# A change to a kernel

A Trainium2 kernel in Tile. Each change is traced through the code before it is run; then its result is given, and at the end why.

## The inputs

From the reference program:

~~~python
kernel_name = 'mk_seq_postln_d1_jaxref_r8_14a54f'
~~~

The reference program's inputs, by name, type and shape:

~~~text
L0_attn_hidden_states: float32 [2, 512, 512]
L0_attn_Wq: float32 [512, 4096]
L0_attn_Wk: float32 [512, 1024]
L0_attn_Wv: float32 [512, 1024]
L0_attn_Wo: float32 [4096, 512]
L0_ffn_W_base: float32 [512, 512]
L0_ffn_b_base: float32 [512]
L0_ffn_W_router: float32 [8, 512]
L0_ffn_b_router: float32 [8]
L0_ffn_lora_A: float32 [8, 512, 16]
L0_ffn_lora_B: float32 [8, 16, 512]
~~~

## The kernel

This version passes the check below.

~~~python
from contextlib import ExitStack, nullcontext
import concourse.bass as bass
import concourse.tile as tile
from concourse import mybir
from concourse.masks import make_identity
from concourse._compat import with_exitstack
F32 = mybir.dt.float32
F32R = mybir.dt.float32r
F16 = mybir.dt.float16
I32 = mybir.dt.int32
AF = mybir.ActivationFunctionType
ALU = mybir.AluOpType
AX = mybir.AxisListType
P = 128
NB, S, HID = 2, 512, 512
NT = S // P
KC = HID // P
NG = 8
HPG = 4
NE, NR = 8, 16
NRAW = 4
NW = 11
NQ = 6
SCALE = float(P) ** -0.5
NEG = -1.0e30
BIG = 3.0e38
EPS = 1e-5
@with_exitstack
def kernel_body(
    ctx: ExitStack,
    tc: tile.TileContext,
    x: bass.AP,
    wq: bass.AP,
    wk: bass.AP,
    wv: bass.AP,
    wo: bass.AP,
    w_base: bass.AP,
    b_base: bass.AP,
    w_router: bass.AP,
    b_router: bass.AP,
    lora_a: bass.AP,
    lora_b: bass.AP,
    out: bass.AP,
):
    nc = tc.nc
    const = ctx.enter_context(tc.tile_pool(name="const", bufs=1))
    sb = ctx.enter_context(tc.tile_pool(name="sb", bufs=1))
    ps = ctx.enter_context(tc.tile_pool(name="ps", bufs=1, space=bass.MemoryType.PSUM))
    x_rows = x.rearrange("b (t p) d -> (b t) p d", p=P)
    out_rows = out.rearrange("b (t p) d -> (b t) p d", p=P)
    warm = const.tile([P, S], mybir.dt.bfloat16, tag="warm", name="warm")
    nc.vector.memset(warm, 0.0)
    wps = ps.tile([P, S], F32, tag="PV", name="wps", bufs=1)
    for j in range(6):
        nc.tensor.matmul(wps, warm[:, :P], warm, start=True, stop=True)
    ident = const.tile([P, P], F32, tag="ident", name="ident")
    make_identity(nc, ident)
    mask = const.tile([P, S], F32, tag="mask", name="mask")
    nc.gpsimd.memset(mask, 0.0)
    nc.gpsimd.affine_select(
        out=mask[:, S - P : S], in_=mask[:, S - P : S], pattern=[[-1, P]],
        compare_op=ALU.is_ge, fill=NEG, base=0, channel_multiplier=1,
    )
    cmh = const.tile([P, 1], F32, tag="cmh", name="cmh")
    nc.gpsimd.memset(cmh, -0.5)
    xT = {}
    acc = {}
    def f(ap):
        return ap.bitcast(F32)
    hist = []
    def sync_load(dst, src):
        with tc.issue_after(hist[-2]) if len(hist) > 1 else nullcontext():
            return nc.sync.dma_start(dst, src)
    def sync_transpose(dst, src):
        hist.append(nc.sync.dma_start_transpose(dst, src).ins)
    def load_raw(src, name):
        raw = sb.tile([P, 512], F32, tag="raw", name=f"raw_{name}", bufs=NRAW)
        view = raw if len(src.shape) == 2 else raw.rearrange("p (a c) -> p a c", a=src.shape[1])
        sync_load(view, src)
        return view
    def split(hi, lo, view, fast=False):
        if fast:
            nc.scalar.copy(hi, view)
        else:
            nc.gpsimd.tensor_scalar(hi, view, 1.0, 1.0, ALU.mult, ALU.mult)
        (nc.vector if fast else nc.gpsimd).tensor_tensor(lo, view, f(hi), ALU.subtract)
    def load_split(hi, lo, src, name):
        split(hi, lo, load_raw(src, name))
    W = {}
    def weight(g, b, j, fast=False):
        name = f"w{g}_{b}_{j}"
        if j < 4:
            c0 = (g * HPG + j) * P
            src = wq[:, c0 : c0 + P]
        elif j < 6:
            src = (wk, wv)[j - 4][:, g * P : (g + 1) * P]
        else:
            r0 = (g * HPG + j - 6) * P
            src = wo[r0 : r0 + P, :]
        if j < 6:
            src = src.rearrange("(c p) d -> p c d", p=P)
        view = load_raw(src, name)
        def finish():
            shape = [P, 2, KC, P] if j < 6 else [P, 2, HID]
            w2 = sb.tile(shape, F32R, tag="w", name=name, bufs=NW)
            split(w2[:, 0], w2[:, 1], view, fast)
            W[(g, b, j)] = w2
        return finish
    def mm3(dst, pairs, first=True, last=True):
        n = len(pairs)
        for j, (a, b) in enumerate(pairs):
            nc.tensor.matmul(dst, a, b, start=first and j == 0, stop=last and j == n - 1)
    def split_psum(hl, psrc):
        nc.scalar.copy(hl[:, 0, :], psrc)
        nc.vector.tensor_tensor(hl[:, 1, :], psrc, f(hl[:, 0, :]), ALU.subtract)
    KT, QT, VT = {}, {}, {}
    def project(dst, g, b, j):
        w2, x2 = W.pop((g, b, j)), xT[b]
        pairs = []
        for c in range(KC):
            xh, xl = x2[:, 0, c, :], x2[:, 1, c, :]
            pairs += [(w2[:, 0, c, :], xh), (w2[:, 0, c, :], xl), (w2[:, 1, c, :], xh)]
        mm3(dst, pairs)
    def proj_k(g, b):
        pk = ps.tile([P, S], F32, tag="pj", name=f"pk{g}_{b}", bufs=2)
        project(pk, g, b, 4)
        k2 = sb.tile([P, 2, S], F32R, tag="K", name=f"k{g}_{b}", bufs=2)
        split_psum(k2, pk)
        kf = sb.tile([P, P], F32, tag="KF", name=f"kf{g}_{b}", bufs=2)
        nc.scalar.copy(kf, pk[:, :P])
        KT[(g, b)] = (k2, kf)
    def proj_q(g, b, h):
        pq = ps.tile([P, S], F32, tag="pj", name=f"pq{g}_{b}_{h}", bufs=2)
        project(pq, g, b, h)
        q2 = sb.tile([P, 2, S - P], F32R, tag="Q", name=f"q{g}_{b}_{h}", bufs=NQ)
        split_psum(q2, pq[:, P:])
        qf = sb.tile([P, P], F32, tag="QF", name=f"qf{g}_{b}_{h}", bufs=NQ)
        nc.scalar.copy(qf, pq[:, :P])
        QT[(g, b, h)] = (q2, qf)
    def proj_v(g, b):
        pv = ps.tile([P, S], F32, tag="pj", name=f"pvp{g}_{b}", bufs=2)
        project(pv, g, b, 5)
        st = sb.tile([P, 4], F32, tag="vst", name=f"vst{g}_{b}", bufs=3)
        nc.vector.tensor_reduce(st[:, 0:1], pv, AX.X, ALU.max, apply_absolute_value=True)
        nc.vector.tensor_scalar(
            st[:, 1:2].bitcast(I32), st[:, 0:1].bitcast(I32), 0x7F800000, None, ALU.bitwise_and
        )
        nc.vector.tensor_scalar(
            st[:, 2:3], st[:, 1:2], 2.0 ** -96, 2.0 ** -14, ALU.max, ALU.mult
        )
        nc.vector.reciprocal(st[:, 3:4], st[:, 2:3])
        nc.vector.tensor_scalar(st[:, 1:2], st[:, 2:3], 2.0 ** -15, None, ALU.mult)
        v2 = sb.tile([P, 2, S], F16, tag="V2", name=f"v2{g}_{b}")
        nc.scalar.activation(v2[:, 0, :], pv, AF.Copy, scale=st[:, 3:4])
        nc.vector.scalar_tensor_tensor(v2[:, 1, :], pv, st[:, 3:4], v2[:, 0, :], ALU.mult, ALU.subtract)
        vt = sb.tile([P, 2 * NT, P], F16, tag="VT", name=f"vt{g}_{b}", bufs=2)
        sync_transpose(vt, v2.rearrange("p a s -> p (a s)"))
        VT[(g, b)] = (vt, st)
    PT = {}
    def unit_a(g, b, i):
        n = P * (i + 1)
        k2, kf = KT[(g, b)]
        phl = sb.tile([P, 2, HPG, n], F16, tag="PHL", name=f"phl{g}_{b}_{i}", bufs=2)
        es = []
        st = sb.tile([P, 4, HPG], F32, tag="ast", name=f"ast{g}_{b}_{i}", bufs=3)
        for h in range(HPG):
            q2, qf = QT[(g, b, h)]
            sc = ps.tile([P, S], F32, tag="S", name=f"s{g}_{b}_{i}_{h}", bufs=4)
            if i == 0:
                mm3(sc[:, :n], [(qf, kf)])
            else:
                qs = slice((i - 1) * P, i * P)
                mm3(sc[:, :n], [
                    (q2[:, 0, qs], k2[:, 0, :n]),
                    (q2[:, 0, qs], k2[:, 1, :n]),
                    (q2[:, 1, qs], k2[:, 0, :n]),
                ])
            nc.vector.tensor_tensor_reduce(
                out=sc[:, :n], in0=sc[:, :n], in1=mask[:, S - n :], scale=-SCALE, scalar=BIG,
                op0=ALU.add, op1=ALU.min, accum_out=st[:, 0, h : h + 1],
            )
            nc.scalar.activation(
                sc[:, :n], sc[:, :n], AF.Exp, bias=st[:, 0, h : h + 1], scale=-1.0, accum_out=st[:, 1, h : h + 1]
            )
            es.append(sc)
            if h % 2 == 0:
                continue
            nc.vector.reciprocal(st[:, 2, h - 1 : h + 1], st[:, 1, h - 1 : h + 1])
            for j in (h - 1, h):
                r15 = st[:, 3, j : j + 1]
                nc.vector.tensor_scalar(r15, st[:, 2, j : j + 1], 32768.0, None, ALU.mult)
                nc.scalar.activation(phl[:, 0, j, :], es[j][:, :n], AF.Copy, scale=r15)
                nc.vector.scalar_tensor_tensor(
                    phl[:, 1, j, :], es[j][:, :n], r15, phl[:, 0, j, :], ALU.mult, ALU.subtract
                )
        pt = sb.tile([P, 2, HPG, i + 1, P], F16, tag="PT", name=f"pt{g}_{b}_{i}", bufs=2)
        sync_transpose(
            pt.rearrange("p a h t q -> p (a h t) q"), phl.rearrange("p a h n -> p (a h n)")
        )
        PT[(g, b, i)] = pt
    OT = {}
    def unit_b(g, b, i):
        vt, st = VT[(g, b)]
        pt = PT.pop((g, b, i))
        pv = ps.tile([P, HPG, P], F32, tag="PV", name=f"pv{g}_{b}_{i}")
        pairs = []
        for kt in range(i + 1):
            vh, vl = vt[:, kt, :], vt[:, NT + kt, :]
            pairs += [(vh, pt[:, 0, :, kt, :]), (vh, pt[:, 1, :, kt, :]), (vl, pt[:, 0, :, kt, :])]
        mm3(pv, pairs)
        o2 = sb.tile([P, 2, HPG, P], F32R, tag="O", name=f"o{g}_{b}_{i}", bufs=2)
        nc.scalar.activation(o2[:, 0], pv, AF.Copy, scale=st[:, 1:2])
        nc.vector.scalar_tensor_tensor(o2[:, 1], pv, st[:, 1:2], f(o2[:, 0]), ALU.mult, ALU.subtract)
        OT[(g, b, i)] = o2
    def unit_c(g, b, i):
        o2 = OT.pop((g, b, i))
        pw = ps.tile([P, HID], F32, tag="wo", name=f"pw{g}_{b}_{i}", bufs=1)
        pairs = []
        for h in range(HPG):
            w2 = W[(g, b, 6 + h)]
            pairs += [(o2[:, 0, h, :], w2[:, 0, :]), (o2[:, 0, h, :], w2[:, 1, :]), (o2[:, 1, h, :], w2[:, 0, :])]
        mm3(pw, pairs)
        a = acc[b * NT + i]
        nc.vector.tensor_tensor(a, a, pw, ALU.add)
    F = {}
    NL = NE * NR + NE
    def ffn_setup():
        base = [sb.tile([P, KC, HID], F32R, tag=f"base{q}", name=f"base{q}") for q in range(2)]
        lar = sb.tile([P, KC, NL], F32, tag="lar", name="lar")
        F["base"], F["lar"] = base, lar
        for ob in range(4):
            raw = sb.tile([P, 512], F32, tag="acc", name=f"rawb{ob}", bufs=8)
            sync_load(raw, w_base[ob * P : (ob + 1) * P, :])
            pt = ps.tile([P, KC, P], F32, tag="pj", name=f"wbt{ob}", bufs=2)
            for c in range(KC):
                nc.tensor.transpose(pt[:, c, :], raw[:, c * P : (c + 1) * P], ident)
            hi, lo = (base[q][:, :, ob * P : (ob + 1) * P] for q in range(2))
            nc.scalar.copy(hi, pt)
            nc.vector.tensor_tensor(lo, pt, f(hi), ALU.subtract)
        raw = sb.tile([P, 512], F32, tag="xf", name="rawr")
        sync_load(raw[:NE, :], w_router)
        pt = ps.tile([P, KC, NE], F32, tag="pj", name="wrt", bufs=2)
        for c in range(KC):
            nc.tensor.transpose(pt[:, c, :], raw[:NE, c * P : (c + 1) * P], ident[:NE, :NE])
        nc.scalar.copy(lar[:, :, NE * NR :], pt)
        for c in range(KC):
            sync_load(
                lar[:, c, : NE * NR].rearrange("p (e r) -> p e r", e=NE),
                lora_a[:, c * P : (c + 1) * P, :].rearrange("e p r -> p e r"),
            )
        lb = sb.tile([P, 2, HID], F32R, tag="lorab", name="lorab")
        load_split(lb[:, 0, :], lb[:, 1, :], lora_b.rearrange("e r o -> (e r) o"), "lorab")
        F["lb"] = lb
        bias = sb.tile([P, HID + NE], F32, tag="ffnbias", name="ffnbias")
        sync_load(bias[:, :HID], b_base.rearrange("(o n) -> o n", o=1).broadcast_to([P, HID]))
        sync_load(bias[:, HID:], b_router.rearrange("(o n) -> o n", o=1).broadcast_to([P, NE]))
        F["bias"] = bias
        kk = sb.tile([P, NE], F32, tag="karr", name="karr")
        for e in range(NE):
            nc.gpsimd.memset(kk[:, e : e + 1], float(e + 1))
        F["k"] = kk
    def behind(engine):
        return tc.issue_after(next(i for i in reversed(nc.cur_bb.bb.instructions) if i.engine == engine))
    def layernorm(dst, src, name, tail):
        st = sb.tile([P, 12], F32, tag="lnst", name=f"ln{name}", bufs=2)
        nc.vector.bn_stats(st[:, 0:6], src)
        nc.vector.bn_aggr(st[:, 6:8], st[:, 0:6])
        nc.vector.tensor_scalar(st[:, 9:10], st[:, 7:8], EPS, None, ALU.add)
        with tc.high_priority():
            nc.gpsimd.tensor_tensor(st[:, 8:9], st[:, 9:10], cmh, ALU.pow)
        yield
        with nullcontext() if tail else behind(mybir.EngineType.DVE):
            nc.vector.tensor_scalar(dst, src, st[:, 6:7], st[:, 8:9], ALU.subtract, ALU.mult)
    def ffn(t, tail):
        base, lar, lb, bias, kk = F["base"], F["lar"], F["lb"], F["bias"], F["k"]
        a = acc[t]
        yield from layernorm(a, a, f"a{t}", tail)
        px = ps.tile([P, KC, P], F32, tag="S" if tail else "wo", name=f"px{t}", bufs=4 if tail else 1)
        for c in range(KC):
            nc.tensor.transpose(px[:, c, :], a[:, c * P : (c + 1) * P], ident)
        xf = sb.tile([P, KC, P], F32, tag="xf", name=f"xf{t}")
        x2 = sb.tile([P, 2, KC, P], F32R, tag="x2", name=f"x2{t}")
        nc.scalar.copy(xf, px)
        nc.scalar.copy(x2[:, 0], px)
        nc.vector.tensor_tensor(x2[:, 1], px, f(x2[:, 0]), ALU.subtract)
        nc.gpsimd.tensor_tensor(a, a, bias[:, :HID], ALU.add)
        yield
        pb = ps.tile([P, NL], F32, tag="S" if tail else "pj", name=f"pb{t}", bufs=4 if tail else 2)
        mm3(pb, [(xf[:, c, :], lar[:, c, :]) for c in range(KC)])
        def base_part():
            pa = ps.tile([P, HID], F32, tag="pj", name=f"pa{t}", bufs=2)
            pairs = []
            for c in range(KC):
                xh, xl = x2[:, 0, c, :], x2[:, 1, c, :]
                pairs += [(xh, base[0][:, c, :]), (xh, base[1][:, c, :]), (xl, base[0][:, c, :])]
            mm3(pa, pairs, last=False)
            return pa
        if tail:
            pa = base_part()
        r = sb.tile([P, 6, NE], F32, tag="rt", name=f"rt{t}", bufs=2)
        s = sb.tile([P, 4], F32, tag="rs", name=f"rs{t}", bufs=2)
        z, zs, zc, sup, tmp, w = (r[:, j, :] for j in range(6))
        nc.vector.tensor_tensor(z, pb[:, NE * NR :], bias[:, HID:], ALU.add)
        nc.vector.max(zs, z)
        nc.vector.tensor_tensor_scan(zc, zs, zs, 0.0, ALU.add, ALU.bypass)
        nc.vector.tensor_tensor(tmp, zs, kk, ALU.mult)
        nc.vector.scalar_tensor_tensor(sup, tmp, 1.0, zc, ALU.add, ALU.is_gt, accum_out=s[:, 0:1])
        nc.vector.scalar_tensor_tensor(tmp, kk, s[:, 0:1], zc, ALU.is_equal, ALU.mult, accum_out=s[:, 1:2])
        nc.vector.reciprocal(s[:, 3:4], s[:, 0:1])
        nc.vector.tensor_scalar(s[:, 2:3], s[:, 1:2], -1.0, s[:, 3:4], ALU.add, ALU.mult)
        nc.vector.tensor_scalar(w, z, s[:, 2:3], 0.0, ALU.subtract, ALU.max)
        hw = sb.tile([P, NE, NR], F32, tag="hw", name=f"hw{t}")
        nc.vector.tensor_tensor(
            hw, pb[:, : NE * NR].rearrange("p (e r) -> p e r", e=NE),
            w.unsqueeze(2).broadcast_to([P, NE, NR]), ALU.mult,
        )
        yield
        ph = ps.tile([P, P], F32, tag="S" if tail else "wo", name=f"phw{t}", bufs=4 if tail else 1)
        nc.tensor.transpose(ph, hw.rearrange("p e r -> p (e r)"), ident)
        h2 = sb.tile([P, 2, P], F32R, tag="h2", name=f"h2{t}")
        split_psum(h2, ph)
        yield
        if not tail:
            pa = base_part()
        mm3(pa, [(h2[:, 0, :], lb[:, 0, :]), (h2[:, 0, :], lb[:, 1, :]), (h2[:, 1, :], lb[:, 0, :])], first=False)
        nc.vector.tensor_tensor(a, a, pa, ALU.add)
        y = sb.tile([P, HID], F32, tag="E", name=f"y{t}", bufs=4)
        yield from layernorm(y, a, f"b{t}", tail)
        nc.sync.dma_start(out_rows[t], y)
        yield
    live = []
    def step_ffn(one=False):
        for gen in live[:1] if one else live[::-1]:
            if next(gen, "end") == "end":
                live.remove(gen)
    def transpose_x(b, t):
        px = ps.tile([P, KC, P], F32, tag=("PV", "pj")[t % 2] if b else "S", name=f"xt{b}_{t}", bufs=1 + t % 2 if b else 4)
        for c in range(KC):
            nc.tensor.transpose(px[:, c, :], acc[b * NT + t][:, c * P : (c + 1) * P], ident)
        hi, lo = (xT[b][:, q, :, t * P : (t + 1) * P] for q in range(2))
        return (
            nc.scalar.copy(hi, px).ins,
            nc.vector.tensor_tensor(lo, px, f(hi), ALU.subtract).ins,
        )
    def load_x(b):
        for t in range(b * NT, b * NT + NT):
            acc[t] = sb.tile([P, HID], F32, tag="acc", name=f"acc{t}", bufs=8)
            if b == 0 and t % 2:
                nc.scalar.dma_start(acc[t], x_rows[t])
            else:
                sync_load(acc[t], x_rows[t])
        xT[b] = sb.tile([P, 2, KC, S], F32R, tag="xT", name=f"xT{b}")
    groups = [(g, b) for b in range(NB) for g in range(NG)]
    units = [(g, b, i if (g, b) != groups[-1] else NT - 1 - i) for g, b in groups for i in range(NT)]
    load_x(0)
    first = [weight(0, 0, 4)]
    first += [weight(0, 0, j, fast=True) for j in (0, 1)]
    first[0]()
    for t in range(NT):
        hi, lo = transpose_x(0, t)
    proj_k(0, 0)
    for j in (2, 3, 5):
        first.append(weight(0, 0, j, fast=True))
    with tc.issue_after(hi), tc.issue_after(lo):
        for h in range(HPG):
            first[1 + h]()
            proj_q(0, 0, h)
        first[5]()
        proj_v(0, 0)
    for j in (6, 7, 8, 9, 4, 0, 1, 5, 2, 3):
        weight(*(groups[0] if j > 5 else groups[1]), j)()
    queue = []
    def advance(new=None):
        while queue:
            queue.pop(0)()
        if new:
            queue.append(weight(*new))
    LB, LC = 1, 2
    for s in range(len(units) + LC):
        if s < len(units):
            g, b, i = units[s]
            k = b * NG + g + 1
            nx = groups[k] if k < len(groups) else None
            n2 = groups[k + 1] if k + 1 < len(groups) else None
            if s == NT * (NG - 1):
                load_x(1)
            unit_a(g, b, i)
            if (g, b) == groups[-1]:
                step_ffn()
            if nx:
                if i == 0 and nx == (0, 1):
                    for t in range(NT):
                        transpose_x(1, t)
                for n, j in (((0, 4), (1, 0)), ((2, 1),), ((3, 5),), ((4, 2), (5, 3)))[i]:
                    if j == 4:
                        proj_k(*nx)
                    elif j == 5:
                        proj_v(*nx)
                    else:
                        proj_q(*nx, j)
                    if n2:
                        advance((*n2, j))
                    else:
                        advance((*nx, 6 + n) if n < HPG else None)
            if s == NT * (NG - 3):
                ffn_setup()
        if s >= LB and s - LB < len(units):
            unit_b(*units[s - LB])
            step_ffn((g, b) != groups[-1])
        if s >= LC:
            n = s - LC
            u = units[n]
            k = u[1] * NG + u[0] + 1
            if u[:2] != groups[-1] and u[:2] != (0, 0) and n % NT == 0:
                for fin in wo_next:
                    fin()
            unit_c(*u)
            if (g, b) == groups[-1]:
                step_ffn()
            if n % NT == NT - 1 and k + 1 < len(groups):
                wo_next = [weight(*groups[k], 6 + h) for h in range(HPG)]
            if u[0] == NG - 1:
                live.append(ffn(u[1] * NT + u[2], u[1] == NB - 1))
    while live:
        step_ffn()
_INS = [
    "L0_attn_hidden_states", "L0_attn_Wq", "L0_attn_Wk", "L0_attn_Wv", "L0_attn_Wo",
    "L0_ffn_W_base", "L0_ffn_b_base", "L0_ffn_W_router", "L0_ffn_b_router",
    "L0_ffn_lora_A", "L0_ffn_lora_B",
]
_OUTS = [((2, 512, 512), "float32")]
def kernel(**inputs):
    import numpy as _np
    import concourse.bacc as _bacc
    import concourse.tile as _tile
    from concourse import mybir as _mybir
    from concourse.bass_utils import run_bass_kernel_spmd as _run
    nc = _bacc.Bacc("TRN2", target_bir_lowering=False, num_devices=1)
    arrays, args = {}, []
    for name in _INS:
        a = _np.ascontiguousarray(inputs[name])
        arrays[f"in_{name}_dram"] = a
        args.append(nc.dram_tensor(f"in_{name}_dram", a.shape, _mybir.dt.from_np(a.dtype), kind="ExternalInput").ap())
    for i, (shape, dtype) in enumerate(_OUTS):
        dt = _mybir.dt.from_np(_np.dtype(dtype))
        args.append(nc.dram_tensor(f"out_{i}_dram", shape, dt, kind="ExternalOutput").ap())
    with _tile.TileContext(nc) as tc:
        kernel_body(tc, *args)
    r = _run(nc, [arrays], core_ids=[0])
    got = tuple(r.results[0][f"out_{i}_dram"] for i in range(len(_OUTS)))
    return got[0]
~~~

## The check

Each version is built for the chip and then run in the instruction-level simulator with its race detector on. The run must end, and the outputs must be finite and agree with the reference within bounds. A version can fail by a data race, a semaphore race, a deadlock, NaN or inf, wrong values, a read of memory that it has not written, or a refusal by the build. The simulator fills memory that was never written with NaN and refuses most reads of bytes that still belong to an earlier tile. Tile gives a tile its slot at its first write; tiles of one tag take their slots in the order in which the code first writes them, while other ready work may be reordered; a deadlock over slots is found when the kernel is built.

## Change 1, to the kernel above

~~~diff
--- before.py
+++ after.py
@@ -8,6 +8,7 @@
 F32R = mybir.dt.float32r
 F16 = mybir.dt.float16
 I32 = mybir.dt.int32
+BF16 = mybir.dt.bfloat16
 AF = mybir.ActivationFunctionType
 ALU = mybir.AluOpType
 AX = mybir.AxisListType
@@ -18,27 +19,28 @@
 NG = 8
 HPG = 4
 NE, NR = 8, 16
-NRAW = 4
-NW = 11
+NL = NE * NR + NE
+NRAW = 10
 NQ = 6
 SCALE = float(P) ** -0.5
 NEG = -1.0e30
 BIG = 3.0e38
 EPS = 1e-5
+TOP = 14
+CUT = 2.0**-24
 @with_exitstack
 def kernel_body(
     ctx: ExitStack,
     tc: tile.TileContext,
     x: bass.AP,
+    xt: bass.AP,
     wq: bass.AP,
     wk: bass.AP,
     wv: bass.AP,
     wo: bass.AP,
     w_base: bass.AP,
-    b_base: bass.AP,
-    w_router: bass.AP,
-    b_router: bass.AP,
-    lora_a: bass.AP,
+    lar_in: bass.AP,
+    bias_in: bass.AP,
     lora_b: bass.AP,
     out: bass.AP,
 ):
@@ -48,7 +50,7 @@
     ps = ctx.enter_context(tc.tile_pool(name="ps", bufs=1, space=bass.MemoryType.PSUM))
     x_rows = x.rearrange("b (t p) d -> (b t) p d", p=P)
     out_rows = out.rearrange("b (t p) d -> (b t) p d", p=P)
-    warm = const.tile([P, S], mybir.dt.bfloat16, tag="warm", name="warm")
+    warm = const.tile([P, S], BF16, tag="warm", name="warm")
     nc.vector.memset(warm, 0.0)
     wps = ps.tile([P, S], F32, tag="PV", name="wps", bufs=1)
     for j in range(6):
@@ -63,7 +65,8 @@
     )
     cmh = const.tile([P, 1], F32, tag="cmh", name="cmh")
     nc.gpsimd.memset(cmh, -0.5)
-    xT = {}
+    ones = const.tile([8, P], F32, tag="ones", name="ones")
+    nc.gpsimd.memset(ones, 1.0)
     acc = {}
     def f(ap):
         return ap.bitcast(F32)
@@ -75,108 +78,164 @@
         hist.append(nc.sync.dma_start_transpose(dst, src).ins)
     def load_raw(src, name):
         raw = sb.tile([P, 512], F32, tag="raw", name=f"raw_{name}", bufs=NRAW)
-        view = raw if len(src.shape) == 2 else raw.rearrange("p (a c) -> p a c", a=src.shape[1])
-        sync_load(view, src)
-        return view
-    def split(hi, lo, view, fast=False):
+        sync_load(raw, src if len(src.shape) == 2 else src.rearrange("p a c -> p (a c)"))
+        return raw
+    def split(hi, lo, view):
+        nc.gpsimd.tensor_scalar(hi, view, 1.0, 1.0, ALU.mult, ALU.mult)
+        nc.gpsimd.tensor_tensor(lo, view, f(hi), ALU.subtract)
+    def split16(hi, lo, view, by, fast=False):
         if fast:
-            nc.scalar.copy(hi, view)
+            nc.scalar.activation(hi, view, AF.Copy, scale=by)
+            nc.vector.scalar_tensor_tensor(lo, view, by, hi, ALU.mult, ALU.subtract)
         else:
+            nc.gpsimd.tensor_scalar(view, view, by, 1.0, ALU.mult, ALU.mult)
             nc.gpsimd.tensor_scalar(hi, view, 1.0, 1.0, ALU.mult, ALU.mult)
-        (nc.vector if fast else nc.gpsimd).tensor_tensor(lo, view, f(hi), ALU.subtract)
-    def load_split(hi, lo, src, name):
-        split(hi, lo, load_raw(src, name))
-    W = {}
-    def weight(g, b, j, fast=False):
-        name = f"w{g}_{b}_{j}"
+            nc.gpsimd.tensor_tensor(lo, view, hi, ALU.subtract)
+    def amax(dst, view):
+        nc.vector.tensor_reduce(dst, view, AX.X, ALU.max, apply_absolute_value=True)
+    def scales(mx, n, name):
+        pt = ps.tile([P, P], F32, tag="pj", name=f"mt{name}", bufs=2)
+        nc.tensor.transpose(pt[:n, :], mx, ident)
+        e = sb.tile([8, 2], F32, tag="sce", name=f"sce{name}", bufs=2)
+        nc.vector.tensor_reduce(e[:n, 0:1], pt[:n, :], AX.X, ALU.max)
+        nc.vector.tensor_scalar(
+            e[:n, 1:2].bitcast(I32), e[:n, 0:1].bitcast(I32), 0x7F800000, None, ALU.bitwise_and
+        )
+        nc.vector.tensor_scalar(e[:n, 0:1], e[:n, 1:2], 2.0**-96, 2.0**-TOP, ALU.max, ALU.mult)
+        dg = sb.tile([8, 8], F32, tag="scd", name=f"scd{name}", bufs=2)
+        nc.vector.tensor_scalar(dg[:n, :n], ident[:n, :n], e[:n, 0:1], None, ALU.mult)
+        pb = ps.tile([P, 8], F32, tag="pj", name=f"mb{name}", bufs=2)
+        nc.tensor.matmul(pb[:, :n], ones[:n, :], dg[:n, :n], start=True, stop=True)
+        sc = sb.tile([P, 2, 8], F32, tag="sc", name=f"sc{name}", bufs=8)
+        nc.vector.tensor_copy(sc[:, 0, :n], pb[:, :n])
+        nc.vector.reciprocal(sc[:, 1, :n], pb[:, :n])
+        return sc
+    W, SC = {}, {}
+    def source(g, j):
         if j < 4:
-            c0 = (g * HPG + j) * P
-            src = wq[:, c0 : c0 + P]
-        elif j < 6:
-            src = (wk, wv)[j - 4][:, g * P : (g + 1) * P]
+            return wq[g * HPG + j]
+        if j < 6:
+            return (wk, wv)[j - 4][g]
+        r0 = (g * HPG + j - 6) * P
+        return wo[r0 : r0 + P, :]
+    def w_tile(g, j):
+        shape = [P, 2, KC, P] if j < 6 else [P, 2, HID]
+        tag, bufs = ("w", 12) if j < 6 else ("wo", 8)
+        W[(g, j)] = sb.tile(shape, F16, tag=tag, name=f"w{g}_{j}", bufs=bufs)
+        return [W[(g, j)][:, q].rearrange("p a c -> p (a c)") if j < 6 else W[(g, j)][:, q] for q in range(2)]
+    def prepare(g, js, fast=False):
+        raws = [load_raw(source(g, j), f"{g}_{j}") for j in js]
+        yield
+        name = f"{g}_{js[0]}"
+        mx = sb.tile([P, 8], F32, tag="mx", name=f"mx{name}", bufs=2)
+        for k, raw in enumerate(raws):
+            amax(mx[:, k : k + 1], raw)
+        n = len(js)
+        if js[0] >= 6:
+            amax(mx[:, n : n + 1], mx[:, :n])
+            sc = scales(mx[:, n : n + 1], 1, name)
         else:
-            r0 = (g * HPG + j - 6) * P
-            src = wo[r0 : r0 + P, :]
-        if j < 6:
-            src = src.rearrange("(c p) d -> p c d", p=P)
-        view = load_raw(src, name)
-        def finish():
-            shape = [P, 2, KC, P] if j < 6 else [P, 2, HID]
-            w2 = sb.tile(shape, F32R, tag="w", name=name, bufs=NW)
-            split(w2[:, 0], w2[:, 1], view, fast)
-            W[(g, b, j)] = w2
-        return finish
+            sc = scales(mx[:, :n], n, name)
+        for k, j in enumerate(js):
+            SC[(g, j)] = [sc[:, q, (0 if j >= 6 else k) : (0 if j >= 6 else k) + 1] for q in range(2)]
+        yield
+        for k, j in enumerate(js):
+            split16(*w_tile(g, j), raws[k], SC[(g, j)][1], fast)
+            if k % 2:
+                yield
+    def run(gen):
+        for _ in gen:
+            pass
+    xT, XS = {}, {}
+    def load_xT(b):
+        raw = sb.tile([P, KC, S], F32, tag="xraw", name=f"xraw{b}")
+        for c in range(KC):
+            if b == 0 and c % 2:
+                nc.scalar.dma_start(raw[:, c, :], xt[b, :, c, :])
+            else:
+                sync_load(raw[:, c, :], xt[b, :, c, :])
+        return raw
+    def split_xT(b, raw):
+        mx = sb.tile([P, 8], F32, tag="mx", name=f"mxx{b}", bufs=2)
+        for c in range(KC):
+            amax(mx[:, c : c + 1], raw[:, c, :])
+        amax(mx[:, 4:5], mx[:, :4])
+        sc = scales(mx[:, 4:5], 1, f"x{b}")
+        xs = sb.tile([P, 2], F32, tag=f"xs{b}", name=f"xs{b}")
+        XS[b] = [xs[:, q : q + 1] for q in range(2)]
+        for q in range(2):
+            nc.vector.tensor_copy(XS[b][q], sc[:, q, 0:1])
+        xT[b] = sb.tile([P, 2, KC, S], F16, tag=f"xT{b}", name=f"xT{b}")
+        for c in range(KC):
+            split16(xT[b][:, 0, c, :], xT[b][:, 1, c, :], raw[:, c, :], XS[b][1], b == 0)
+    def load_x(b):
+        for t in range(b * NT, b * NT + NT):
+            acc[t] = sb.tile([P, HID], F32, tag="acc", name=f"acc{t}", bufs=8)
+            sync_load(acc[t], x_rows[t])
     def mm3(dst, pairs, first=True, last=True):
         n = len(pairs)
         for j, (a, b) in enumerate(pairs):
             nc.tensor.matmul(dst, a, b, start=first and j == 0, stop=last and j == n - 1)
-    def split_psum(hl, psrc):
-        nc.scalar.copy(hl[:, 0, :], psrc)
-        nc.vector.tensor_tensor(hl[:, 1, :], psrc, f(hl[:, 0, :]), ALU.subtract)
-    KT, QT, VT = {}, {}, {}
+    def cut_psum(hi, lo, psrc, by):
+        nc.scalar.activation(hi, psrc, AF.Copy, scale=by)
+        nc.vector.scalar_tensor_tensor(lo, psrc, by, hi, ALU.mult, ALU.subtract)
+    KT, QT, VT, LM = {}, {}, {}, {}
     def project(dst, g, b, j):
-        w2, x2 = W.pop((g, b, j)), xT[b]
+        w2, x2 = W[(g, j)], xT[b]
         pairs = []
         for c in range(KC):
             xh, xl = x2[:, 0, c, :], x2[:, 1, c, :]
             pairs += [(w2[:, 0, c, :], xh), (w2[:, 0, c, :], xl), (w2[:, 1, c, :], xh)]
         mm3(dst, pairs)
+    def factors(g, b):
+        lm = sb.tile([P, 8], F32, tag="lm", name=f"lm{g}_{b}", bufs=3)
+        tx = XS[b][0]
+        nc.vector.tensor_scalar(lm[:, 4:5], SC[(g, 4)][0], tx, None, ALU.mult)
+        for h in range(HPG):
+            nc.vector.tensor_scalar(lm[:, 5:6], SC[(g, h)][0], tx, lm[:, 4:5], ALU.mult, ALU.mult)
+            nc.vector.tensor_scalar(
+                lm[:, h : h + 1], lm[:, 5:6], -SCALE * 2.0**48, -(2.0**-80), ALU.mult, ALU.min
+            )
+        LM[(g, b)] = lm
     def proj_k(g, b):
         pk = ps.tile([P, S], F32, tag="pj", name=f"pk{g}_{b}", bufs=2)
         project(pk, g, b, 4)
-        k2 = sb.tile([P, 2, S], F32R, tag="K", name=f"k{g}_{b}", bufs=2)
-        split_psum(k2, pk)
-        kf = sb.tile([P, P], F32, tag="KF", name=f"kf{g}_{b}", bufs=2)
-        nc.scalar.copy(kf, pk[:, :P])
-        KT[(g, b)] = (k2, kf)
+        k2 = sb.tile([P, 2, S], F16, tag="K", name=f"k{g}_{b}", bufs=2)
+        cut_psum(k2[:, 0, :], k2[:, 1, :], pk, CUT)
+        KT[(g, b)] = k2
     def proj_q(g, b, h):
         pq = ps.tile([P, S], F32, tag="pj", name=f"pq{g}_{b}_{h}", bufs=2)
         project(pq, g, b, h)
-        q2 = sb.tile([P, 2, S - P], F32R, tag="Q", name=f"q{g}_{b}_{h}", bufs=NQ)
-        split_psum(q2, pq[:, P:])
-        qf = sb.tile([P, P], F32, tag="QF", name=f"qf{g}_{b}_{h}", bufs=NQ)
-        nc.scalar.copy(qf, pq[:, :P])
-        QT[(g, b, h)] = (q2, qf)
+        q2 = sb.tile([P, 2, S], F16, tag="Q", name=f"q{g}_{b}_{h}", bufs=NQ)
+        cut_psum(q2[:, 0, :], q2[:, 1, :], pq, CUT)
+        QT[(g, b, h)] = q2
     def proj_v(g, b):
         pv = ps.tile([P, S], F32, tag="pj", name=f"pvp{g}_{b}", bufs=2)
         project(pv, g, b, 5)
-        st = sb.tile([P, 4], F32, tag="vst", name=f"vst{g}_{b}", bufs=3)
-        nc.vector.tensor_reduce(st[:, 0:1], pv, AX.X, ALU.max, apply_absolute_value=True)
-        nc.vector.tensor_scalar(
-            st[:, 1:2].bitcast(I32), st[:, 0:1].bitcast(I32), 0x7F800000, None, ALU.bitwise_and
-        )
-        nc.vector.tensor_scalar(
-            st[:, 2:3], st[:, 1:2], 2.0 ** -96, 2.0 ** -14, ALU.max, ALU.mult
-        )
-        nc.vector.reciprocal(st[:, 3:4], st[:, 2:3])
-        nc.vector.tensor_scalar(st[:, 1:2], st[:, 2:3], 2.0 ** -15, None, ALU.mult)
         v2 = sb.tile([P, 2, S], F16, tag="V2", name=f"v2{g}_{b}")
-        nc.scalar.activation(v2[:, 0, :], pv, AF.Copy, scale=st[:, 3:4])
-        nc.vector.scalar_tensor_tensor(v2[:, 1, :], pv, st[:, 3:4], v2[:, 0, :], ALU.mult, ALU.subtract)
+        cut_psum(v2[:, 0, :], v2[:, 1, :], pv, CUT)
         vt = sb.tile([P, 2 * NT, P], F16, tag="VT", name=f"vt{g}_{b}", bufs=2)
         sync_transpose(vt, v2.rearrange("p a s -> p (a s)"))
-        VT[(g, b)] = (vt, st)
+        VT[(g, b)] = vt
+        factors(g, b)
     PT = {}
     def unit_a(g, b, i):
         n = P * (i + 1)
-        k2, kf = KT[(g, b)]
+        k2, lm = KT[(g, b)], LM[(g, b)]
         phl = sb.tile([P, 2, HPG, n], F16, tag="PHL", name=f"phl{g}_{b}_{i}", bufs=2)
         es = []
         st = sb.tile([P, 4, HPG], F32, tag="ast", name=f"ast{g}_{b}_{i}", bufs=3)
         for h in range(HPG):
-            q2, qf = QT[(g, b, h)]
+            q2 = QT[(g, b, h)]
             sc = ps.tile([P, S], F32, tag="S", name=f"s{g}_{b}_{i}_{h}", bufs=4)
-            if i == 0:
-                mm3(sc[:, :n], [(qf, kf)])
-            else:
-                qs = slice((i - 1) * P, i * P)
-                mm3(sc[:, :n], [
-                    (q2[:, 0, qs], k2[:, 0, :n]),
-                    (q2[:, 0, qs], k2[:, 1, :n]),
-                    (q2[:, 1, qs], k2[:, 0, :n]),
-                ])
+            qs = slice(i * P, (i + 1) * P)
+            mm3(sc[:, :n], [
+                (q2[:, 0, qs], k2[:, 0, :n]),
+                (q2[:, 0, qs], k2[:, 1, :n]),
+                (q2[:, 1, qs], k2[:, 0, :n]),
+            ])
             nc.vector.tensor_tensor_reduce(
-                out=sc[:, :n], in0=sc[:, :n], in1=mask[:, S - n :], scale=-SCALE, scalar=BIG,
+                out=sc[:, :n], in0=sc[:, :n], in1=mask[:, S - n :], scale=lm[:, h : h + 1], scalar=BIG,
                 op0=ALU.add, op1=ALU.min, accum_out=st[:, 0, h : h + 1],
             )
             nc.scalar.activation(
@@ -189,10 +248,7 @@
             for j in (h - 1, h):
                 r15 = st[:, 3, j : j + 1]
                 nc.vector.tensor_scalar(r15, st[:, 2, j : j + 1], 32768.0, None, ALU.mult)
-                nc.scalar.activation(phl[:, 0, j, :], es[j][:, :n], AF.Copy, scale=r15)
-                nc.vector.scalar_tensor_tensor(
-                    phl[:, 1, j, :], es[j][:, :n], r15, phl[:, 0, j, :], ALU.mult, ALU.subtract
-                )
+                cut_psum(phl[:, 0, j, :], phl[:, 1, j, :], es[j][:, :n], r15)
         pt = sb.tile([P, 2, HPG, i + 1, P], F16, tag="PT", name=f"pt{g}_{b}_{i}", bufs=2)
         sync_transpose(
             pt.rearrange("p a h t q -> p (a h t) q"), phl.rearrange("p a h n -> p (a h n)")
@@ -200,7 +256,7 @@
         PT[(g, b, i)] = pt
     OT = {}
     def unit_b(g, b, i):
-        vt, st = VT[(g, b)]
+        vt = VT[(g, b)]
         pt = PT.pop((g, b, i))
         pv = ps.tile([P, HPG, P], F32, tag="PV", name=f"pv{g}_{b}_{i}")
         pairs = []
@@ -208,52 +264,39 @@
             vh, vl = vt[:, kt, :], vt[:, NT + kt, :]
             pairs += [(vh, pt[:, 0, :, kt, :]), (vh, pt[:, 1, :, kt, :]), (vl, pt[:, 0, :, kt, :])]
         mm3(pv, pairs)
-        o2 = sb.tile([P, 2, HPG, P], F32R, tag="O", name=f"o{g}_{b}_{i}", bufs=2)
-        nc.scalar.activation(o2[:, 0], pv, AF.Copy, scale=st[:, 1:2])
-        nc.vector.scalar_tensor_tensor(o2[:, 1], pv, st[:, 1:2], f(o2[:, 0]), ALU.mult, ALU.subtract)
+        o2 = sb.tile([P, 2, HPG, P], F16, tag="O", name=f"o{g}_{b}_{i}", bufs=2)
+        cut_psum(o2[:, 0], o2[:, 1], pv, 2.0**-15)
         OT[(g, b, i)] = o2
-    def unit_c(g, b, i):
+    def out_factor(g, b):
+        lm = LM[(g, b)]
+        nc.vector.tensor_scalar(lm[:, 6:7], SC[(g, 5)][0], XS[b][0], SC[(g, 6)][0], ALU.mult, ALU.mult)
+        nc.vector.tensor_scalar(lm[:, 7:8], lm[:, 6:7], 2.0**24, None, ALU.mult)
+    def unit_c(g, b, i, first):
         o2 = OT.pop((g, b, i))
+        if first:
+            out_factor(g, b)
         pw = ps.tile([P, HID], F32, tag="wo", name=f"pw{g}_{b}_{i}", bufs=1)
         pairs = []
         for h in range(HPG):
-            w2 = W[(g, b, 6 + h)]
+            w2 = W[(g, 6 + h)]
             pairs += [(o2[:, 0, h, :], w2[:, 0, :]), (o2[:, 0, h, :], w2[:, 1, :]), (o2[:, 1, h, :], w2[:, 0, :])]
         mm3(pw, pairs)
         a = acc[b * NT + i]
-        nc.vector.tensor_tensor(a, a, pw, ALU.add)
+        nc.vector.scalar_tensor_tensor(a, pw, LM[(g, b)][:, 7:8], a, ALU.mult, ALU.add)
     F = {}
-    NL = NE * NR + NE
     def ffn_setup():
         base = [sb.tile([P, KC, HID], F32R, tag=f"base{q}", name=f"base{q}") for q in range(2)]
+        for c in range(KC):
+            split(base[0][:, c, :], base[1][:, c, :], load_raw(w_base[:, c, :], f"base{c}"))
+            yield
         lar = sb.tile([P, KC, NL], F32, tag="lar", name="lar")
+        sync_load(lar, lar_in)
         F["base"], F["lar"] = base, lar
-        for ob in range(4):
-            raw = sb.tile([P, 512], F32, tag="acc", name=f"rawb{ob}", bufs=8)
-            sync_load(raw, w_base[ob * P : (ob + 1) * P, :])
-            pt = ps.tile([P, KC, P], F32, tag="pj", name=f"wbt{ob}", bufs=2)
-            for c in range(KC):
-                nc.tensor.transpose(pt[:, c, :], raw[:, c * P : (c + 1) * P], ident)
-            hi, lo = (base[q][:, :, ob * P : (ob + 1) * P] for q in range(2))
-            nc.scalar.copy(hi, pt)
-            nc.vector.tensor_tensor(lo, pt, f(hi), ALU.subtract)
-        raw = sb.tile([P, 512], F32, tag="xf", name="rawr")
-        sync_load(raw[:NE, :], w_router)
-        pt = ps.tile([P, KC, NE], F32, tag="pj", name="wrt", bufs=2)
-        for c in range(KC):
-            nc.tensor.transpose(pt[:, c, :], raw[:NE, c * P : (c + 1) * P], ident[:NE, :NE])
-        nc.scalar.copy(lar[:, :, NE * NR :], pt)
-        for c in range(KC):
-            sync_load(
-                lar[:, c, : NE * NR].rearrange("p (e r) -> p e r", e=NE),
-                lora_a[:, c * P : (c + 1) * P, :].rearrange("e p r -> p e r"),
-            )
         lb = sb.tile([P, 2, HID], F32R, tag="lorab", name="lorab")
-        load_split(lb[:, 0, :], lb[:, 1, :], lora_b.rearrange("e r o -> (e r) o"), "lorab")
+        split(lb[:, 0, :], lb[:, 1, :], load_raw(lora_b, "lorab"))
         F["lb"] = lb
         bias = sb.tile([P, HID + NE], F32, tag="ffnbias", name="ffnbias")
-        sync_load(bias[:, :HID], b_base.rearrange("(o n) -> o n", o=1).broadcast_to([P, HID]))
-        sync_load(bias[:, HID:], b_router.rearrange("(o n) -> o n", o=1).broadcast_to([P, NE]))
+        sync_load(bias, bias_in.broadcast_to([P, HID + NE]))
         F["bias"] = bias
         kk = sb.tile([P, NE], F32, tag="karr", name="karr")
         for e in range(NE):
@@ -318,13 +361,14 @@
         ph = ps.tile([P, P], F32, tag="S" if tail else "wo", name=f"phw{t}", bufs=4 if tail else 1)
         nc.tensor.transpose(ph, hw.rearrange("p e r -> p (e r)"), ident)
         h2 = sb.tile([P, 2, P], F32R, tag="h2", name=f"h2{t}")
-        split_psum(h2, ph)
+        nc.scalar.copy(h2[:, 0, :], ph)
+        nc.vector.tensor_tensor(h2[:, 1, :], ph, f(h2[:, 0, :]), ALU.subtract)
         yield
         if not tail:
             pa = base_part()
         mm3(pa, [(h2[:, 0, :], lb[:, 0, :]), (h2[:, 0, :], lb[:, 1, :]), (h2[:, 1, :], lb[:, 0, :])], first=False)
         nc.vector.tensor_tensor(a, a, pa, ALU.add)
-        y = sb.tile([P, HID], F32, tag="E", name=f"y{t}", bufs=4)
+        y = sb.tile([P, HID], F32, tag="y", name=f"y{t}", bufs=2)
         yield from layernorm(y, a, f"b{t}", tail)
         nc.sync.dma_start(out_rows[t], y)
         yield
@@ -333,102 +377,97 @@
         for gen in live[:1] if one else live[::-1]:
             if next(gen, "end") == "end":
                 live.remove(gen)
-    def transpose_x(b, t):
-        px = ps.tile([P, KC, P], F32, tag=("PV", "pj")[t % 2] if b else "S", name=f"xt{b}_{t}", bufs=1 + t % 2 if b else 4)
-        for c in range(KC):
-            nc.tensor.transpose(px[:, c, :], acc[b * NT + t][:, c * P : (c + 1) * P], ident)
-        hi, lo = (xT[b][:, q, :, t * P : (t + 1) * P] for q in range(2))
-        return (
-            nc.scalar.copy(hi, px).ins,
-            nc.vector.tensor_tensor(lo, px, f(hi), ALU.subtract).ins,
-        )
-    def load_x(b):
-        for t in range(b * NT, b * NT + NT):
-            acc[t] = sb.tile([P, HID], F32, tag="acc", name=f"acc{t}", bufs=8)
-            if b == 0 and t % 2:
-                nc.scalar.dma_start(acc[t], x_rows[t])
-            else:
-                sync_load(acc[t], x_rows[t])
-        xT[b] = sb.tile([P, 2, KC, S], F32R, tag="xT", name=f"xT{b}")
-    groups = [(g, b) for b in range(NB) for g in range(NG)]
+    groups = [(g, b) for g in range(NG - 2) for b in range(NB)]
+    groups += [(g, b) for b in range(NB) for g in (NG - 2, NG - 1)]
+    starts = {g: groups.index((g, 0)) for g in range(NG)}
     units = [(g, b, i if (g, b) != groups[-1] else NT - 1 - i) for g, b in groups for i in range(NT)]
+    raw0 = load_xT(0)
+    first = [prepare(0, js, True) for js in ((4, 0), (1, 2, 3, 5))]
+    next(first[0])
+    next(first[1])
+    split_xT(0, raw0)
+    run(first[0])
+    proj_k(0, 0)
+    proj_q(0, 0, 0)
+    run(first[1])
+    for h in (1, 2, 3):
+        proj_q(0, 0, h)
+    proj_v(0, 0)
     load_x(0)
-    first = [weight(0, 0, 4)]
-    first += [weight(0, 0, j, fast=True) for j in (0, 1)]
-    first[0]()
-    for t in range(NT):
-        hi, lo = transpose_x(0, t)
-    proj_k(0, 0)
-    for j in (2, 3, 5):
-        first.append(weight(0, 0, j, fast=True))
-    with tc.issue_after(hi), tc.issue_after(lo):
-        for h in range(HPG):
-            first[1 + h]()
-            proj_q(0, 0, h)
-        first[5]()
-        proj_v(0, 0)
-    for j in (6, 7, 8, 9, 4, 0, 1, 5, 2, 3):
-        weight(*(groups[0] if j > 5 else groups[1]), j)()
-    queue = []
-    def advance(new=None):
-        while queue:
-            queue.pop(0)()
-        if new:
-            queue.append(weight(*new))
+    run(prepare(0, (6, 7, 8, 9)))
+    raw1 = load_xT(1)
+    split_xT(1, raw1)
+    load_x(1)
+    jobs = []
+    def advance():
+        for gen in jobs[:1]:
+            if next(gen, "end") == "end":
+                jobs.remove(gen)
     LB, LC = 1, 2
     for s in range(len(units) + LC):
         if s < len(units):
             g, b, i = units[s]
-            k = b * NG + g + 1
-            nx = groups[k] if k < len(groups) else None
-            n2 = groups[k + 1] if k + 1 < len(groups) else None
-            if s == NT * (NG - 1):
-                load_x(1)
+            k = s // NT
+            nx = groups[k + 1] if k + 1 < len(groups) else None
+            if i == 0 and (g, b) != groups[-1]:
+                for g2 in range(1, NG):
+                    if starts[g2] == k + 2:
+                        jobs.append(prepare(g2, (4, 0, 1, 5, 2, 3)))
+                    if starts[g2] == k + 1:
+                        jobs.append(prepare(g2, (6, 7, 8, 9)))
+                if k == 8:
+                    jobs.append(ffn_setup())
+            advance()
             unit_a(g, b, i)
             if (g, b) == groups[-1]:
                 step_ffn()
             if nx:
-                if i == 0 and nx == (0, 1):
-                    for t in range(NT):
-                        transpose_x(1, t)
-                for n, j in (((0, 4), (1, 0)), ((2, 1),), ((3, 5),), ((4, 2), (5, 3)))[i]:
+                for j in ((4, 0), (1,), (5,), (2, 3))[i]:
                     if j == 4:
                         proj_k(*nx)
                     elif j == 5:
                         proj_v(*nx)
                     else:
                         proj_q(*nx, j)
-                    if n2:
-                        advance((*n2, j))
-                    else:
-                        advance((*nx, 6 + n) if n < HPG else None)
-            if s == NT * (NG - 3):
-                ffn_setup()
+                    advance()
         if s >= LB and s - LB < len(units):
             unit_b(*units[s - LB])
             step_ffn((g, b) != groups[-1])
+            advance()
         if s >= LC:
             n = s - LC
             u = units[n]
-            k = u[1] * NG + u[0] + 1
-            if u[:2] != groups[-1] and u[:2] != (0, 0) and n % NT == 0:
-                for fin in wo_next:
-                    fin()
-            unit_c(*u)
+            unit_c(*u, n % NT == 0)
+            advance()
             if (g, b) == groups[-1]:
                 step_ffn()
-            if n % NT == NT - 1 and k + 1 < len(groups):
-                wo_next = [weight(*groups[k], 6 + h) for h in range(HPG)]
             if u[0] == NG - 1:
                 live.append(ffn(u[1] * NT + u[2], u[1] == NB - 1))
     while live:
         step_ffn()
-_INS = [
-    "L0_attn_hidden_states", "L0_attn_Wq", "L0_attn_Wk", "L0_attn_Wv", "L0_attn_Wo",
-    "L0_ffn_W_base", "L0_ffn_b_base", "L0_ffn_W_router", "L0_ffn_b_router",
-    "L0_ffn_lora_A", "L0_ffn_lora_B",
-]
 _OUTS = [((2, 512, 512), "float32")]
+def _layout(inputs):
+    import numpy as np
+    a = {k.split("_", 2)[2]: np.asarray(v) for k, v in inputs.items()}
+    def blocks(w):
+        return w.reshape(KC, P, -1, P).transpose(2, 1, 0, 3)
+    def rows(w):
+        return w.reshape(KC, P, -1).transpose(1, 0, 2)
+    x = a["hidden_states"]
+    lar = np.concatenate([a["lora_A"].transpose(1, 0, 2).reshape(HID, NE * NR), a["W_router"].T], axis=1)
+    out = {
+        "x": x,
+        "xt": x.transpose(0, 2, 1).reshape(NB, KC, P, S).transpose(0, 2, 1, 3),
+        "wq": blocks(a["Wq"]),
+        "wk": blocks(a["Wk"]),
+        "wv": blocks(a["Wv"]),
+        "wo": a["Wo"],
+        "base": rows(a["W_base"].T),
+        "lar": rows(lar),
+        "bias": np.concatenate([a["b_base"], a["b_router"]])[None, :],
+        "lora_b": a["lora_B"].reshape(NE * NR, HID),
+    }
+    return {k: np.ascontiguousarray(v) for k, v in out.items()}
 def kernel(**inputs):
     import numpy as _np
     import concourse.bacc as _bacc
@@ -437,8 +476,7 @@
     from concourse.bass_utils import run_bass_kernel_spmd as _run
     nc = _bacc.Bacc("TRN2", target_bir_lowering=False, num_devices=1)
     arrays, args = {}, []
-    for name in _INS:
-        a = _np.ascontiguousarray(inputs[name])
+    for name, a in _layout(inputs).items():
         arrays[f"in_{name}_dram"] = a
         args.append(nc.dram_tensor(f"in_{name}_dram", a.shape, _mybir.dt.from_np(a.dtype), kind="ExternalInput").ap())
     for i, (shape, dtype) in enumerate(_OUTS):
~~~

### Trace

1. Diff in order.
   - Constants: NL, NRAW=10, TOP, CUT; NW goes.
   - Arguments: xt, lar_in and bias_in are host-prepared. New const tile `ones`.
   - `load_raw`, `split16`, `amax` and `scales` use tags sce, scd, sc, mx and two pj tiles.
   - `w_tile`: tag w has 12 slots, tag wo (SBUF) has 8. `prepare` becomes a generator.
   - `load_xT`/`split_xT`: tags xraw, xs0/1, xT0/1.
   - K, Q and O become F16. `factors`/`out_factor` use tag lm, 3 slots. The scale of `tensor_tensor_reduce` becomes a [P,1] operand.
   - `unit_c` multiplies while adding. `ffn_setup` becomes a generator. y moves to tag y, bufs=2.
   - Group order is changed to (0,0),(0,1)…(5,1),(6,0),(7,0),(6,1),(7,1). `jobs` replaces `queue`. `_layout` is new.

2. Arguments. `split("_", 2)[2]` turns L0_ffn_W_base into W_base. The dict order x, xt, wq, wk, wv, wo, base, lar, bias, lora_b matches the signature. `blocks` gives [block, P, KC, P], so `wq[g*HPG+j]` is [P,4,128], which flattens to 512. This agrees with the raw tile.

3. SBUF. Large tags in bytes per partition: const 4096, raw 20480, w 24576, wo 16384, xraw 8192, xT 16384, acc 16384, K 4096, Q 12288, V2 2048, VT 4096, PHL 16384, PT 16384, O 4096, base 16384, lar 2176, lorab 4096, bias 2080, xf 2048, x2 4096, hw+h2 1536, y 4096. The sum is 202400, plus about 1.5 KB of small tiles. The usable size is about 212992, so it fits. PSUM: PV 1 + pj 2 + S 4 + wo 1 = 8 banks.

4. Number range. With TOP=14, scaled inputs lie below 2^15. A 512-term sum stays below 2^39, and CUT brings it below 2^15, inside F16. The mask: (s + NEG) times lm, with |lm| at least 2^-80, gives about 8e5, so exp of its negative is 0. `ALU.min` with -(2^-80) closes that. That (in0+in1) is formed before the scale follows from the passing code, where NEG times -SCALE must be positive.

5. Is every W written before use? prepare(g, w) starts at k=starts-2 and needs 6 advances. A full group gives 5+4+4+5=18, and the first two trips give 3+3. At k=11 jobs holds wo6 (5) and w7 (6), 11 in all. All names exist in time. w7 takes the slots of w5, last read by the projections of (5,1) at k=10.

6. wo7 is split at s=48, in the code before `unit_c` of n=46 and n=47, which still read wo5. Does this lock? Those unit_c calls need only o2 of (5,1), which nothing of wo7 feeds; the Pool split simply waits. It closes. lm: the tile of group m is last read at s=4m+5 and is replaced at k=m+2. sc, 8 slots, outlives its readers likewise.

7. The FFN generators of batch 0 now meet a different schedule. Before, they were appended at s=30..33, and `live[:1]` stepped one at a time. Four generators times 7 calls is 28 steps, over before s=60. Now (7,0) is group 13, so G0..G3 are appended at s=54, 55, 56, 57.

8. Run by hand. s=55..59 step G0 through calls 1..5. At s=60 (g,b) is groups[-1], so `step_ffn()` steps `live[::-1]` three times per unit:
   - after unit_a: G3 c1, G2 c1, G1 c1, G0 c6;
   - after unit_b: G3 c2, G2 c2, G1 c2, G0 ends;
   - after unit_c: G3 c3, G2 c3, G1 c3;
   - s=61: c4 of all three, then c5, then c6.
   G1..G3 have tail=False, and since each `step_ffn()` now steps all of `live`, they run in lockstep.

9. lnst, 2 slots: G0's second layernorm tile is held until its c6 apply, which `behind(DVE)` puts after G1's c1. Is that a cycle? G3's tile is released by its own c2 apply, which follows only a unit_b instruction. G2 and then G1 can reuse that free slot. Assuming slots come from a free pool, this does not close a cycle.

10. x2, one slot. G3 c2 writes x2(G3). Its last reader is `base_part()`, which for `if not tail: pa = base_part()` sits in c5. G2 c2 then writes px(G2) in PSUM tag "wo", bufs=1, and `nc.scalar.copy(x2[:, 0], px)` must wait for x2(G3) to be released. Until then px(G2) keeps the only "wo" bank.

11. G1 c2 needs px(G1) in that same bank, so it waits for px(G2). Its layernorm apply is also placed behind G2's x2 subtract. xf(G1) therefore cannot be written, and `mm3(pb, [(xf[:, c, :], lar[:, c, :]) ...])` of G1 in c3 cannot start.

12. Can base_part(G3) run first and free x2? It writes pa(G3) with tag "pj". First writes of "pj" in code order are pb(G3), pb(G2), pb(G1) (all c3), then pa(G3) (c5). The last group has no projections. Tiles of one tag are first written in that order, so pa(G3) waits for pb(G1). The ring is: pa(G3) → pb(G1) → xf(G1) → px(G1) → px(G2) release → x2(G2) → x2(G3) release → the matmuls of pa(G3). Nothing in it depends on timing.

13. Does the tail branch break the ring? It gives "S" banks and an early base_part only to batch 1, since the flag is `u[1] == NB - 1`; G1..G3 have u[1]=0. They cannot escape.

14. Remaining: the pointer `scale=lm[:, h : h + 1]` in `tensor_tensor_reduce` is the riskiest new operand. The Trainium skill does not say whether this instruction takes one, and no printed line forbids it. Pool `tensor_scalar` in place on raw touches SBUF only, which is legal.

15. Weighing: layout, space, ranges and weight slots hold. The cycle over x2, PSUM "wo" and "pj" is certain on every schedule that keeps tag order, and would be found while slots are allotted at build. The forecast is a deadlock; a refusal of the pointer scale is the lesser possibility.

Verdict before the run: it deadlocks (chance of passing: 8 in 100).

### Result

The version deadlocked.

~~~text
DeadlockException: Deadlock detected!
Tile x22_6936 (needed by I-6938, InstTensorCopy from kernel.py::327) is waiting for a slot of tag 'x2' of pool 'sb' (bufs=1); all of that tag's slots are held by x23_6924.
Tile o7_1_3_7091 (needed by I-7092, InstActivation from kernel.py::180) is waiting for a slot of tag 'O' of pool 'sb' (bufs=2); all of that tag's slots are held by o6_1_2_6802, o6_1_3_6914.
Tile hw2_7001 (needed by I-7002, InstTensorTensor from kernel.py::356) is waiting for a slot of tag 'hw' of pool 'sb' (bufs=1); all of that tag's slots are held by hw3_6983.
Tile pv7_1_2_7225 (needed by I-7226, InstMatmult from kernel.py::178) is waiting for a slot of tag 'PV' of pool 'ps' (bufs=1); all of that tag's slots are held by pv7_1_3_7078.
Tile pt7_1_0_7294 (needed by I-7295, InstDmaTransposeAnt from kernel.py::78) is waiting for a slot of tag 'PT' of pool 'sb' (bufs=2); all of that tag's slots are held by pt7_1_1_7223, pt7_1_2_7061.
If the tiles on a line above must be live at the same time, raise bufs= for their tag or give some of them another tag.
  line 485, in kernel: with _tile.TileContext(nc) as tc:
~~~

## Trying a fix

Steps 8 and 10 to 12 found this. `x22_6936` waits for the one slot held by `x23_6924`, and `hw2_7001` waits for `hw3_6983`. The repair tried here finishes batch 0's generators one at a time before the last group steps all of `live`.

~~~diff
--- before.py
+++ after.py
@@ -419,4 +419,6 @@
                     jobs.append(ffn_setup())
             advance()
+            while s == len(units) - NT and live:
+                step_ffn(True)
             unit_a(g, b, i)
             if (g, b) == groups[-1]:
~~~

G0 to G3 are all appended by s=57, so the drain at s=60 ends them in series. Each then writes and reads its `x2`, `hw`, "wo" and "pj" tiles before the next starts. At s=63 `live` holds only batch 1, stepped as in the passing kernel; its `y` is written and stored within one call, so two slots suffice. The new pointer scale and the F16 ranges, never run so far, are the remaining risk. Chance of passing: 87 in 100.

The patched version passed the check.

The run confirms that ending batch 0's generators in series before the last group removes the ring, and the check passes with the new `scale` operand and F16 ranges; the patched version was not run on a chip. It cures the fault for the check. It gives up the stepping of the 23 remaining batch 0 calls between the last group's units: they now stand in the code ahead of `unit_a` at s=60.

## Why change 1 failed

The rule that decides is stated under "The check": tiles of one tag are first written in code order, so a generator's late tile cannot pass its neighbours' earlier ones. The step counts come from the code. Before change 1, appends at s=30 to 33 and one step per trip from s=31 used up all 28 calls by s=58, so batch 0 never met the branch that steps all of `live`.

On a chip. The build stops while the instructions are being ordered, so no program exists and nothing reaches a chip.

The trace in hindsight. Steps 8 and 10 to 12 decided it and hold. The recount agrees: appends at s=54 to 57, five calls of G0 by s=59, and three steps per trip at s=60 to 63. The SBUF terms sum to 202400. Step 9 rested on an assumption about free slots; the message shows G2 already past `lnst`, since it stands at its x2 copy. Step 14's open doubt, the pointer `scale=lm[:, h : h + 1]`, is settled as far as the check goes, because the patched version keeps it and passes. The ring leaves out the second wait, on `hw`, and the stalled `O` tiles; neither is needed.

To carry over. When a change reorders work groups or moves where generators start, recount how many steps each gets before a branch that advances all of them together, and check that interleaving against every tag with fewer slots than generators in flight, single-slot tags first, where a tile's last reader sits in a later yield than its first write.
